# A change to a kernel

A Trainium2 kernel in raw Bass. Each change is traced through the code before it is run; then its result is given, and at the end why.

## The inputs

From the reference program:

~~~python
kernel_name = 'mk_prb_d2_jaxref_r4_36f51a'
~~~

The reference program's inputs, by name, type and shape:

~~~text
L0_attn_x: float32 [1, 2048, 512]
L0_attn_wq: float32 [512, 512]
L0_attn_wk: float32 [512, 128]
L0_attn_wv: float32 [512, 128]
L0_attn_wo: float32 [512, 512]
L0_ffn_W_up: float32 [2048, 512]
L0_ffn_W_gate: float32 [2048, 512]
L0_ffn_W_down: float32 [512, 2048]
L1_attn_Wq: float32 [512, 512]
L1_attn_bq: float32 [512]
L1_attn_Wk: float32 [512, 512]
L1_attn_bk: float32 [512]
L1_attn_Wv: float32 [512, 512]
L1_attn_bv: float32 [512]
L1_attn_Wg: float32 [512, 512]
L1_attn_bg: float32 [512]
L1_ffn_Wa: float32 [512, 1536]
L1_ffn_Wp: float32 [512, 512]
L1_ffn_w_std: float32 [16]
L1_ffn_w_rec: float32 [16]
~~~

## The kernel

This version passes the check below. Parts that the changes do not touch are left out, as marked.

~~~python
from contextlib import ExitStack
import numpy as np
import concourse.bass as bass
from concourse import mybir
F32 = mybir.dt.float32
F32R = mybir.dt.float32r
ALU = mybir.AluOpType
ACT = mybir.ActivationFunctionType
AX = mybir.AxisListType
P = 128
TOK = 2048
DIM = 512
KT = DIM // P
# ... lines 14 to 16 left out
NCH = TOK // CH
TPC = CH // P
# ... lines 19 to 23 left out
ATTN0 = dict(HG=4, KH=1, VH=1, DH=16, VW=32, SCALE=16 ** -0.5, GROUPS=8, HALVES=2)
ATTN1 = dict(HG=2, KH=2, VH=2, DH=32, VW=32, SCALE=32 ** -0.5, GROUPS=8)
# ... lines 26 to 28 left out
def layernorm_steps(c, X, xh, xl, xc, sq, std, rstd, mean, var, ones_mean, eps, S):
# ... lines 30 to 66 left out
    def act_high(act):
        act.wait_ge(S["scaled"], c + 1)
        act.activation(xh[:, :, chunk(c)], xc[:, :, :], ACT.Copy).then_inc(S["high"], 1)
# ... lines 70 to 75 left out
def product(pe, out, wh, wl, xh, xl):
    for k in range(KT):
        pe.matmul(out, wh(k), xh(k), start=k == 0, stop=False)
        pe.matmul(out, wh(k), xl(k), start=False, stop=False)
# ... lines 80 to 82 left out
def project0(nc, keep, done_with, A, X, xh, xl, ones_mean, eps, D):
    with ExitStack() as ctx:
# ... lines 85 to 91 left out
        COLS = QK0 + P
# ... lines 93 to 97 left out
        wh, wl = sb("wh", [P, KT, COLS], F32R), sb("wl", [P, KT, COLS], F32R)
# ... lines 99 to 106 left out
        parts = sb("parts", [P, 3, 8])
# ... lines 108 to 112 left out
        w_in = [sem(f"w_in{k}") for k in range(KT)]
        w_high, w_low = sem("w_high"), sem("w_low")
# ... lines 115 to 132 left out
        for n, (c, j) in enumerate(tiles):
# ... lines 134 to 143 left out
        def _(sp):
            def load_rope(c):
                sp.dma_start(rope[c % 2][:, :, :], D["rope"][:, :, chunk(c)]).then_inc(rope_in[c % 2], 16)
            for c in range(NCH):
                sp.dma_start(X[:, :, chunk(c)], D["x"].rearrange("(k p) n -> p k n", p=P)[:, :, chunk(c)])\
                    .then_inc(S["x_in"][c], 16)
                for k in ([2 * c, 2 * c + 1] if c < 2 else []):
                    if k >= 2:
                        sp.wait_ge(w_low, k - 1)
                    sp.dma_start(w_raw[k % 2][:, :], D["w0"][k * P:(k + 1) * P, :]).then_inc(w_in[k], 16)
# ... lines 154 to 157 left out
            for n, (c, j) in enumerate(tiles):
                b = n % NO
                sp.wait_ge(low_done, n + 1)
                for s, t in enumerate((oh[b], ol[b])):
# ... lines 162 to 189 left out
        def _(pe):
            L = [layernorm_steps(c, X, xh, xl, xc, sq, std, rstd, mean, var, ones_mean, eps, S) for c in range(NCH)]
            def project_pair(c, p):
# ... lines 193 to 195 left out
                for i in range(2):
                    cols = slice((2 * p + i) * P, (2 * p + i + 1) * P)
                    mm = product(pe, pair[n % 2][:, i, :], lambda k: wh[:, k, cols], lambda k: wl[:, k, cols],
# ... lines 199 to 202 left out
            pe.wait_ge(w_low, KT)
            for c in range(NCH):
# ... lines 205 to 214 left out
                for t in range(TPC):
                    cols = slice(c * CH + t * P, c * CH + (t + 1) * P)
                    mm = product(pe, ps_v[:, t, :], lambda k: xh[:, k, cols], lambda k: xl[:, k, cols],
                                 lambda k: wh[:, k, QK0:], lambda k: wl[:, k, QK0:])
                mm.then_inc(v_done, 1)
        @block.scalar
        def _(act):
# ... lines 222 to 224 left out
            def abs_piece(n):
                act.wait_ge(piece_in[n % 2], 16 * (n // 2 + 1))
                act.activation(piece[n % 2][:, :], piece[n % 2][:, :], ACT.Abs,
                               accum_out=parts[:, n // 8, n % 8:n % 8 + 1]).then_inc(summed, 1)
# ... lines 229 to 231 left out
            def high(n):
# ... lines 233 to 235 left out
                act.activation(oh[n % NO][:, :], rot[n % 2][:, :], ACT.Copy).then_inc(high_done, 1)
# ... lines 237 to 239 left out
            for k in range(KT):
                act.wait_ge(w_in[k], 16)
                act.activation(wh[:, k, :], w_raw[k % 2][:, :], ACT.Copy).then_inc(w_high, 1)
# ... lines 243 to 268 left out
        def _(dve):
            L = [layernorm_steps(c, X, xh, xl, xc, sq, std, rstd, mean, var, ones_mean, eps, S) for c in range(NCH)]
            def rotate(c, p):
# ... lines 272 to 290 left out
                for i, (q, op) in enumerate(outs):
# ... lines 292 to 296 left out
            for k in range(KT):
                dve.wait_ge(w_high, k + 1)
                dve.tensor_tensor(wl[:, k, :], w_raw[k % 2][:, :], wh[:, k, :].bitcast(F32), ALU.subtract)\
                    .then_inc(w_low, 1)
# ... lines 301 to 314 left out
                if more:
                    L[c + 1]["low"](dve)
                rotate(c, 2)
                dve.wait_ge(v_done, c + 1)
                if c >= 2:
                    dve.wait_ge(v_out[c % 2], 16)
                dve.tensor_copy(v_sb[c % 2][:, :, :, 0:16],
                                ps_v[:, :, :].rearrange("p t (j d) -> p j t d", j=8)).then_inc(v_staged, 1)
            dve.wait_ge(summed, n_pieces)
            dve.tensor_reduce(A["abs_sums"][:, :], parts[:, :, :], AX.X, ALU.add)
PASS2_STEPS = [(c, t) for c in range(NCH) for t in range(TPC * (c + 1))]
STEPS = len(PASS2_STEPS)
def first_col(c, t):
    return max(0, t - TPC * c) * P
def gathered(c, t):
    return t == TPC * c + TPC - 1
def open_col(c, t):
    return 0 if gathered(c, t) else max(0, t + 1 - TPC * c) * P
LEAD0 = 13
def attention(nc, shared, name, cfg, D, n_layer, neg_ident, mask, X, w_d):
    HG, VH, DH, VW, SCALE = (cfg[k] for k in ("HG", "VH", "DH", "VW", "SCALE"))
    GROUPS, HALVES = cfg["GROUPS"], cfg["HALVES"]
    q_d, k_d, v_d, o_d, z_d, m_d = (D[f"{x}{n_layer}"] for x in "qkvozm")
    PAIRS = HG // 2
    KC = 3 * DH
    KM = KC + 2
    ROWS = P // HALVES
    ONES0 = KC // 32 * 32
# ... lines 343 to 348 stand in the diff
    ROWS_F = HG * TPC
    ZN = HG * CH // P
    GK = GROUPS // KT
    HT = GK * HG
    RUNS = [(c, g) for c in range(NCH) for g in range(GROUPS)]
    CHUNK_BLOCKS = [[(i, kc) for i in range(TPC * c, TPC * (c + 1)) for kc in range(c + 1) if i * P > kc * CH] + [(None, c)]
                    for c in range(NCH)]
    BLOCKS = [(b, i, kc, p) for b, (c, g) in enumerate(RUNS) for i, kc in CHUNK_BLOCKS[c] for p in range(PAIRS)]
    FIRST_BLOCK, LAST_BLOCK = {}, {}
    for n, (b, i, kc, p) in enumerate(BLOCKS):
        FIRST_BLOCK.setdefault(b, n)
        LAST_BLOCK[b] = n
    STEP_LIST = [(b, t) for b, (c, g) in enumerate(RUNS) for t in range(TPC * (c + 1))]
    STEPS0 = len(STEP_LIST)
    FIRST_STEP = [STEP_LIST.index((b, 0)) for b in range(len(RUNS))]
    LAST_STEP = {(FIRST_STEP + [STEPS0])[b + 1] - 1: b for b in range(len(RUNS))}
    PHASE = [FIRST_STEP[c * GROUPS] for c in range(NCH)] + [STEPS0]
    FLIP_AT = {LAST_BLOCK[b] + 1 + 2 * PAIRS: b for b in range(len(RUNS))}
    Z_OUT = Z_DELAY + 1
# ... lines 368 to 373 stand in the diff
        c = sum(s >= at for at in PHASE[1:NCH])
        done = (s - PHASE[c]) / (PHASE[c + 1] - PHASE[c])
        ahead = LEAD0 + TPC * (c + done if c < NCH - 1 else c)
        return int(PAIRS * (s + 1 + ahead))
    LAST_TICK = max(FLIP_AT)
    TICKS = {-1: range(0, PAIRS * LEAD0)}
    for s in range(STEPS0):
        TICKS[s] = range(TICKS[s - 1].stop, max(TICKS[s - 1].stop, issued(s)))
    SLOT = {}
    for s in range(-1, STEPS0):
        for n in TICKS[s]:
            if n in FLIP_AT:
                SLOT["flip", FLIP_AT[n]] = len(SLOT)
            if n < len(BLOCKS):
                SLOT["max", n] = len(SLOT)
        if s in OUT_STEP:
            SLOT["out", OUT_STEP[s]] = len(SLOT)
    with ExitStack() as ctx:
        def sb(n, shape, dt=F32):
            return ctx.enter_context(nc.sbuf_tensor(f"{name}_{n}", shape, dt))
        def psum(n, shape):
            return ctx.enter_context(nc.psum_tensor(f"{name}_{n}", shape, F32))
        def sem(n):
            return shared(f"at_{n}")
        k_st = sb("k", [P, GROUPS, TOK], F32R)
        v_st = sb("v", [P, GROUPS, QT, VW])
        q_st = [sb(f"q{i}", [P, HG // HALVES, CH], F32R) for i in range(NQ)]
        ex = [sb(f"ex{i}", [P, 2, CH]) for i in range(NE)]
# ... lines 402 to 404 left out
        rows = [sb(f"rows{i}", [ROWS_F, 2, P], F32R) for i in range(2)]
        z = [sb(f"z{i}", [P, ZN]) for i in range(NZ)]
        zr = [sb(f"zr{i}", [P, ZN]) for i in range(NZ)]
        low_k, low_q = [sb(f"low_{n}", [P, TPC, P // HALVES], F32R) for n in "kq"]
        o_raw, z_raw = sb("o_raw", [P, CH]), sb("z_raw", [P, CH])
        oh, ol = sb("oh", [P, KT, CH], F32R), sb("ol", [P, KT, CH], F32R)
        wh, wl = sb("wh", [P, KT, DIM], F32R), sb("wl", [P, KT, DIM], F32R)
        ps_1 = [psum(f"ps_1{i}", [P, 2, CH]) for i in range(2)]
        ps_s = [psum(f"ps_s{i}", [P, CH]) for i in range(3)]
        ps_o = psum("ps_o", [P, CH])
        blank, part_init = sem("blank"), sem("part_init")
        k_in, v_in = [sem(f"k_in{i}") for i in range(NCH + 1)], [sem(f"v_in{c}") for c in range(NCH)]
        q_in = [sem(f"q_in{i}") for i in range(NQ)]
        scores1, taken1 = sem("scores1"), sem("taken1")
        part_max, row_high = sem("part_max"), sem("row_high")
        rows_out = [sem(f"rows_out{i}") for i in range(2)]
        rows_in = [sem(f"rows_in{i}") for i in range(NQ)]
        scores2, exp_done, pv_done = sem("scores2"), sem("exp_done"), sem("pv_done")
        staged = sem("staged")
        stored = [sem(f"stored{i}") for i in range(2)]
        z_in = [sem(f"z_in{i}") for i in range(NZ)]
        z_out = [sem(f"z_out{i}") for i in range(NZ)]
        inverse = sem("inverse")
        w_in, w_high, w_low = [sem(f"w_in{i}") for i in range(2)], sem("w_high"), sem("w_low")
        raw_in, normed, o_high, o_low = sem("raw_in"), sem("normed"), sem("o_high"), sem("o_low")
        part_out, last_out = sem("part_out"), sem("last_out")
        K_LOADS = 16 * 3 * HALVES
        FIRST_G = 2
# ... lines 433 to 440 stand in the diff
                        r0 = e * ROWS + n * DH
                        sp.dma_start(k_st[r0:r0 + DH, g0:g1, chunk(c)].bitcast(F32),
                                     k_d[part, g0:g1].rearrange("g r n -> r g n")[:, :, chunk(c)]).then_inc(landed, 16)
            def load_q(b):
                c, g = RUNS[b]
                q_heads = q_d[:, g * HG:(g + 1) * HG].rearrange("s (p e) r n -> e s r p n", e=HALVES)
                for n, part in enumerate((0, 0, 1)):
                    for e in range(HALVES):
                        r0 = e * ROWS + n * DH
                        sp.dma_start(q_st[b % NQ][r0:r0 + DH, :, :].bitcast(F32), q_heads[e, part][:, :, chunk(c)])\
                            .then_inc(q_in[b % NQ], 16)
            def load_v(c):
                sp.dma_start(v_st[:, :, TPC * c:TPC * (c + 1), :].rearrange("p g t w -> p g (t w)"),
                             v_d.rearrange("g p f -> p g f")[:, :, TPC * VW * c:TPC * VW * (c + 1)]).then_inc(v_in[c], 16)
            def put_rows(f):
                c, g = RUNS[f]
                sp.wait_ge(taken1, SLOT["flip", f] + 1)
                sp.dma_start(m_d[f].rearrange("s r q -> r s q"), rows[f % 2][:, :, :].bitcast(F32))\
                    .then_inc(rows_out[f % 2], 16)
                sp.wait_ge(rows_out[f % 2], 16 * (f // 2 + 1))
                m_half = m_d[f].rearrange("s (p e i) q -> e s p (i q)", p=HG // HALVES, e=HALVES)
                for e in range(HALVES):
                    r0 = e * ROWS + KC
                    sp.dma_start(q_st[f % NQ][r0:r0 + 2, :, :].bitcast(F32), m_half[e]).then_inc(rows_in[f % NQ], 16)
            def store(b):
                c, g = RUNS[b]
                sp.wait_ge(staged, b + 1)
                sp.dma_start(o_d[g * HG:(g + 1) * HG, :, chunk(c)].rearrange("h r n -> (h r) n"), o_sb[b % 2][:, :])\
                    .then_inc(stored[b % 2], 16)
            def load_sums(b):
                c, g = RUNS[b]
                sp.wait_ge(stored[b % 2], 16 * (b // 2 + 1))
                if b >= NZ:
                    sp.wait_ge(inverse, b - NZ + 1)
                src = o_d[g * HG:(g + 1) * HG, VD, chunk(c)].rearrange("h (m n) -> h m n", n=ZN)
                sp.dma_start(z[b % NZ][:, :], src).then_inc(z_in[b % NZ], 16)
            def store_sums(b):
                c, g = RUNS[b]
                sp.wait_ge(inverse, b + 1)
                sp.dma_start(z_d.rearrange("(g h) (c m n) -> g c h m n", h=HG, c=NCH, n=ZN)[g, c], zr[b % NZ][:, :])\
                    .then_inc(z_out[b % NZ], 16)
            def load_output(c, k):
                last = c * GROUPS + GK * (k + 1) - 1
                for b in range(last - GK + 1, last + 1):
                    sp.wait_ge(z_out[b % NZ], 16 * (b // NZ + 1))
                if c * KT + k > 0:
                    sp.wait_ge(o_low, c * KT + k)
                else:
                    sp.wait_ge(w_low, KT)
                sp.dma_start(o_raw[:, :], o_d[k * HT:(k + 1) * HT, 0:VD, chunk(c)]).then_inc(raw_in, 16)
                sp.dma_start(z_raw[:, :], z_d[k * HT:(k + 1) * HT, chunk(c)].unsqueeze(1).to_broadcast([HT, VD, CH]))\
                    .then_inc(raw_in, 16)
            load_q(0)
# ... lines 494 to 522 stand in the diff
                    store_sums(LAST_STEP[s - Z_OUT])
                if s in PREP_AT:
                    load_output(*PREP_AT[s])
            for b in range(2):
                sp.wait_ge(stored[b], 16 * len(RUNS) // 2)
            for b in range(NZ):
                sp.wait_ge(z_out[b], 16 * len(RUNS) // NZ)
        @block.gpsimd
        def _(pool):
            n = 0
            for c in range(NCH):
                for e in range(HALVES):
                    if c == 0 and e == 0:
                        continue
                    if n > 0:
                        pool.wait_ge(blank, n + 1)
                    r0 = e * ROWS + ONES0
                    pool.memset(k_st[r0:r0 + 32, :, chunk(c)].bitcast(F32), 1.0).then_inc(blank, 1)
                    n += 1
            pool.wait_ge(blank, NCH * HALVES)
            for j in range(NCH * KT):
                k = j % KT
                pool.wait_ge(raw_in, 32 * (j + 1))
                pool.tensor_tensor(o_raw[:, :], o_raw[:, :], z_raw[:, :], ALU.mult).then_inc(normed, 1)
                pool.wait_ge(o_high, j + 1)
                pool.tensor_tensor(ol[:, k, :], o_raw[:, :], oh[:, k, :].bitcast(F32), ALU.subtract).then_inc(o_low, 1)
        @block.scalar
        def _(act):
            def stage(b):
                act.wait_ge(pv_done, FIRST_STEP[b] + TPC * (RUNS[b][0] + 1))
# ... lines 553 to 573 stand in the diff
                    unit = s * PAIRS + h // 2
                    act.wait_ge(scores2, n + 1)
                    if h % 2 == 0 and unit >= NE:
                        act.wait_ge(pv_done, (unit - NE) // PAIRS + 1)
                    act.activation(ex[unit % NE][:, h % 2, off:CH], ps_s[n % 3][:, off:CH], ACT.Exp, scale=SCALE)\
                        .then_inc(exp_done, 1)
            stage(len(RUNS) - 1)
            for s in range(STEPS0, STEPS0 + PREP + 5):
                if s - 4 in PREP_AT:
                    high(*PREP_AT[s - 4])
        @block.tensor
        def _(pe):
            def max_scores(n):
                b, i, kc, p = BLOCKS[n]
                c, g = RUNS[b]
                q, m = q_st[b % NQ], SLOT["max", n]
                if n == FIRST_BLOCK[b]:
                    pe.wait_ge(q_in[b % NQ], K_LOADS * (b // NQ + 1))
                    if b == 0:
                        pe.wait_ge(k_in[NCH], K_LOADS)
                    elif b == FIRST_G:
                        pe.wait_ge(k_in[0], K_LOADS)
                    elif g == 0:
                        pe.wait_ge(k_in[c], K_LOADS)
                if m >= 2:
                    pe.wait_ge(taken1, m - 1)
                if i is not None:
                    w = min(CH, i * P - kc * CH)
                    for e in (1, 0):
                        h = 2 * p + e
                        r0, cols = h % HALVES * ROWS, slice(i * P - c * CH, (i + 1) * P - c * CH)
                        mm = pe.matmul(ps_1[m % 2][:, e, 0:w], q[r0:r0 + KC, h // HALVES, cols],
                                       k_st[r0:r0 + KC, g, kc * CH:kc * CH + w], start=True, stop=True)
                else:
                    for j in range(TPC):
                        for e in (1, 0):
                            h = 2 * p + e
                            r0, tile = h % HALVES * ROWS, slice(j * P, (j + 1) * P)
                            pe.matmul(ps_1[m % 2][:, e, tile], q[r0:r0 + KC, h // HALVES, tile],
                                      k_st[r0:r0 + KC, g, c * CH + j * P:c * CH + (j + 1) * P], start=j == 0, stop=False)
                    sel = mask["q"][0]
                    for part in range(HALVES):
                        for e in (1, 0):
                            r0 = (2 * p + e) % HALVES * ROWS
                            cols = ps_1[m % 2][:, e, :].rearrange("p (j s k) -> p s j k", j=TPC, s=HALVES)[:, part]
                            mm = pe.matmul(cols, sel[r0:r0 + ROWS, part, :], low_q[r0:r0 + ROWS, :, :],
                                           start=False, stop=part == HALVES - 1)
                mm.then_inc(scores1, 1)
            def flip(f):
                m = SLOT["flip", f]
                pe.wait_ge(part_max, f + 1)
# ... lines 625 to 630 stand in the diff
                pe.matmul(out, wh[:, k, cols], ol[:, k, :], start=False, stop=False)
                return pe.matmul(out, wl[:, k, cols], oh[:, k, :], start=False, stop=stop)
            def output(c, m):
                slot = SLOT["out", (c, m)]
                if (c, m) == (0, 0):
                    pe.wait_ge(w_low, KT)
                pe.wait_ge(o_low, KT * (c + 1))
                pe.wait_ge(taken1, slot - 1)
                for k in range(KT):
                    mm = add_k(ps_1[slot % 2][:, 0, :], c, k, m, k == 0, k == KT - 1)
                mm.then_inc(scores1, 1)
            def scores(s, h):
                b, t = STEP_LIST[s]
                c, g = RUNS[b]
                n = s * HG + h
                off = open_col(c, t)
                r0 = h % HALVES * ROWS
                if n >= 3:
                    pe.wait_ge(exp_done, n - 2)
                pe.matmul(ps_s[n % 3][:, off:CH], k_st[r0:r0 + KM, g, t * P:(t + 1) * P],
                          q_st[b % NQ][r0:r0 + KM, h // HALVES, off:CH], start=True, stop=True).then_inc(scores2, 1)
            def scores_gathered(s, p):
                b, t = STEP_LIST[s]
                c, g = RUNS[b]
                n = s * HG + 2 * p
                if n >= 2:
                    pe.wait_ge(exp_done, n - 1)
                for j in range(TPC):
                    for e in range(2):
                        h = 2 * p + e
                        r0, tile = h % HALVES * ROWS, slice(j * P, (j + 1) * P)
                        pe.matmul(ps_s[(n + e) % 3][:, tile], k_st[r0:r0 + KM, g, c * CH + j * P:c * CH + (j + 1) * P],
                                  q_st[b % NQ][r0:r0 + KM, h // HALVES, tile], start=j == 0, stop=False)
                sel = mask["k"][0]
                for part in range(HALVES):
                    for e in range(2):
                        r0 = (2 * p + e) % HALVES * ROWS
                        cols = ps_s[(n + e) % 3][:, :].rearrange("p (j s q) -> p s j q", j=TPC, s=HALVES)[:, part]
                        mm = pe.matmul(cols, sel[r0:r0 + ROWS, part, :], low_k[r0:r0 + ROWS, :, :],
                                       start=False, stop=part == HALVES - 1)
                        if part == HALVES - 1:
                            mm.then_inc(scores2, 1)
            def times_v(s, c0, c1):
                b, t = STEP_LIST[s]
                c, g = RUNS[b]
                if gathered(c, t):
                    parts = [(TPC * c + j, slice(j * P, (j + 1) * P)) for j in range(c0 // P, c1 // P)]
                else:
                    parts = [(t, slice(max(c0, open_col(c, t)), c1))]
                if parts[0][1].start >= c1:
                    return
                if (g, t) == (0, 0):
                    pe.wait_ge(v_in[c], 16)
                pe.wait_ge(exp_done, (s + 1) * HG)
                if t == 0 and b > 0:
                    pe.wait_ge(staged, b)
                first = t == 0 and (c0 == 0 or open_col(c, t) >= c0)
                for tile, cols in parts:
                    for h in range(HG):
                        mm = pe.matmul(ps_o[h * CT:h * CT + VW, cols], v_st[:, g, tile, :],
                                       ex[(s * PAIRS + h // 2) % NE][:, h % 2, cols],
                                       start=first, stop=gathered(c, t) and cols.stop == CH)
                if c1 == CH:
                    mm.then_inc(pv_done, 1)
            def spin(out, count):
                for _ in range(count):
                    pe.matmul(out, mask["k"][0][:, 0, :], k_st[:, 0, 0:CH], start=True, stop=True)
            pe.wait_ge(part_init, 4)
            for n in TICKS[-1]:
                if n in FLIP_AT:
                    flip(FLIP_AT[n])
                max_scores(n)
                if n >= TICKS[-1].stop - 4:
# ... lines 704 to 710 stand in the diff
                    pe.wait_ge(rows_in[b % NQ], 16 * HALVES * (b // NQ + 1))
                ticks = TICKS[s]
                for p in range(PAIRS):
                    mine = ticks[len(ticks) * p // PAIRS:len(ticks) * (p + 1) // PAIRS]
                    if gathered(c, t):
                        scores_gathered(s, p)
                    else:
                        scores(s, 2 * p)
                    for n in mine:
                        if n in FLIP_AT:
                            flip(FLIP_AT[n])
                        if n < len(BLOCKS):
                            max_scores(n)
                    if not gathered(c, t):
                        scores(s, 2 * p + 1)
                    if s > 0:
                        times_v(s - 1, p * CH // PAIRS, (p + 1) * CH // PAIRS)
                if s in OUT_STEP:
                    output(*OUT_STEP[s])
                if s in PART_STEP:
                    k, m = PART_STEP[s]
                    if m == 0:
                        pe.wait_ge(o_low, KT * (NCH - 1) + k + 1)
                    if (k, m) == (0, 0):
                        pe.wait_ge(taken1, len(SLOT))
                    add_k(ps_1[m // 2][:, m % 2, :], NCH - 1, k, m, k == 0, False)
            times_v(STEPS0 - 1, 0, CH)
            pe.wait_ge(o_low, KT * NCH)
            for m in range(KT):
                add_k(ps_1[m // 2][:, m % 2, :], NCH - 1, KT - 1, m, False, True).then_inc(last_out, 1)
        @block.vector
        def _(dve):
            dve.memset(k_st[ONES0:ONES0 + 32, :, chunk(0)].bitcast(F32), 1.0).then_inc(blank, 1)
            for part in mx_part:
                dve.memset(part[:, :, :, :], NEG).then_inc(part_init, 1)
# ... lines 746 to 749 left out
            def maxima(n):
                b, i, kc, p = BLOCKS[n]
                c, g = RUNS[b]
# ... lines 753 to 756 left out
                bank, part = ps_1[m % 2], mx_part[b % 2]
                if i is not None:
                    w = min(CH, i * P - kc * CH)
                    dve.tensor_reduce(part[:, 2 * p:2 * p + 2, i - TPC * c, kc], bank[:, :, 0:w], AX.X, ALU.max).then_inc(taken1, 1)
                else:
                    dve.tensor_reduce(part[:, 2 * p:2 * p + 2, :, NCH],
                                      bank[:, :, :].rearrange("p e (j k) -> p e j k", j=TPC), AX.X, ALU.max).then_inc(taken1, 1)
            def whole_max(b, n):
                c, g = RUNS[b]
# ... lines 766 to 768 left out
            def take_rows(f):
                m = SLOT["flip", f]
                high, low = rows[f % 2][:, 0, :], rows[f % 2][:, 1, :]
                bank = ps_1[m % 2][0:ROWS_F, 0, 0:P]
                dve.wait_ge(scores1, m + 1)
                if f >= 2:
                    dve.wait_ge(rows_out[f % 2], 16 * (f // 2))
                dve.tensor_copy(high, bank).then_inc(row_high, 1)
                dve.wait_ge(row_high, f + 1)
                dve.tensor_tensor(low, bank, high.bitcast(F32), ALU.subtract).then_inc(taken1, 1)
            def add_output(c, m):
                slot = SLOT["out", (c, m)]
                dve.wait_ge(scores1, slot + 1)
                dve.tensor_tensor(X[:, m, chunk(c)], X[:, m, chunk(c)], ps_1[slot % 2][:, 0, :], ALU.add)\
                    .then_inc(taken1, 1)
            def invert(b):
                dve.wait_ge(z_in[b % NZ], 16 * (b // NZ + 1))
                if b >= NZ:
                    dve.wait_ge(z_out[b % NZ], 16 * (b // NZ))
                dve.reciprocal(zr[b % NZ][:, :], z[b % NZ][:, :]).then_inc(inverse, 1)
            def low_weight(k):
                dve.wait_ge(w_high, k + 1)
                dve.tensor_tensor(wl[:, k, :], (o_raw, z_raw)[k % 2][:, :], wh[:, k, :].bitcast(F32), ALU.subtract)\
                    .then_inc(w_low, 1)
            for s in range(-1, STEPS0 + Z_DELAY + 1):
                for n in TICKS.get(s, ()):
                    if n in FLIP_AT:
                        take_rows(FLIP_AT[n])
                    if n < len(BLOCKS):
                        maxima(n)
                        b = BLOCKS[n][0]
                        if LAST_BLOCK[b] == n:
# ... lines 801 to 809 stand in the diff
                dve.wait_ge(last_out, m + 1)
                last = dve.tensor_tensor(X[:, m, chunk(NCH - 1)], X[:, m, chunk(NCH - 1)], ps_1[m // 2][:, m % 2, :], ALU.add)
            last.then_inc(part_out, 1)
            dve.wait_ge(part_out, 1)
def attention_two(nc, shared, name, cfg, D, n_layer, neg_ident, mask):
    HG, DH, SCALE, GROUPS = (cfg[k] for k in ("HG", "DH", "SCALE", "GROUPS"))
    q_d, k_d, v_d, o_d, s_d, z_d, m_d = (D[f"{x}{n_layer}"] for x in "qkvoszm")
    LEAD1 = 24
    KC = 3 * DH
    KM = KC + 2
    OR = HG * DH
    NS = 3
    NE = 8
    NZ = 4
    Z_AFTER, Z_LOAD, Z_DELAY = 6, 12, 22
    ROWS_F = HG * TPC
    ZN = HG * CH // P
    BLOCKS = [(g, i, kc) for g in range(GROUPS) for i in range(QT) for kc in range(i // TPC + 1)]
    LAST_BLOCK = {(g, i // TPC): n for n, (g, i, kc) in enumerate(BLOCKS)}
    FLIP_AT = {n + 3: f for f, n in enumerate(sorted(LAST_BLOCK.values()))}
    STEP_LIST = [(g, c, t) for g in range(GROUPS) for c, t in PASS2_STEPS]
    LAST_STEP = {s: (g, c) for s, (g, c, t) in enumerate(STEP_LIST) if t == TPC * c + TPC - 1}
    SUMS_AT = {s + Z_AFTER + LEAD1: g * NCH + c for s, (g, c) in LAST_STEP.items()}
    END = len(STEP_LIST) + Z_AFTER
    def entry(n):
        return min(n, len(BLOCKS)) + sum(at <= n for at in FLIP_AT) + sum(at <= n for at in SUMS_AT)
    def flip_entry(n):
        return min(n, len(BLOCKS)) + sum(at <= n for at in FLIP_AT) - 1 + sum(at < n for at in SUMS_AT)
# ... lines 838 to 842 left out
    with ExitStack() as ctx:
# ... lines 844 to 863 left out
        ps_1 = [psum(f"ps_1{i}", [P, HG, CH]) for i in range(2)]
        ps_s = [psum(f"ps_s{i}", [P, CH]) for i in range(3)]
        ps_o = psum("ps_o", [P, CH])
        blank, part_init = sem("blank"), sem("part_init")
        landed, v_landed = [sem(f"landed{i}") for i in range(NS)], [sem(f"v_landed{i}") for i in range(NS)]
# ... lines 869 to 880 left out
        PIECES = 7
# ... lines 882 to 884 left out
        def _(sp):
            def load(g, pieces):
# ... lines 887 to 890 left out
                for n, (k_part, q_part) in enumerate(((0, 0), (1, 0), (0, 1))):
                    part = slice(n * DH, (n + 1) * DH)
                    moves.append((k_st[s][part].bitcast(F32), k_heads[k_part]))
                    moves.append((q_st[s][part].bitcast(F32), q_heads[q_part]))
                for n in pieces:
                    if n < PIECES - 1:
                        sp.dma_start(*moves[n]).then_inc(landed[s], 16)
                    else:
                        sp.dma_start(v_st[s][:, :, :, :].rearrange("p h t w -> p (h t w)"), v_d[g]).then_inc(v_landed[s], 16)
            def put_rows(f, n):
# ... lines 901 to 903 left out
                for part in range(2):
                    sp.dma_start(m_d[f, part], rows[b][part][:, :].bitcast(F32)).then_inc(rows_out[b], 16)
# ... lines 906 to 932 left out
            for s in range(-1, len(STEP_LIST) + Z_DELAY + 2):
# ... lines 934 to 937 left out
                if 0 <= s and g < GROUPS and at in range(0, 2 * PIECES, 2):
# ... lines 939 to 949 left out
            for b in range(2):
                sp.wait_ge(stored[b], 16 * NCH * GROUPS // 2)
            for b in range(NZ):
                sp.wait_ge(z_out[b], 16 * NCH * GROUPS // NZ)
        @block.gpsimd
        def _(pool):
# ... lines 956 to 968 left out
            for s, (g, c, t) in enumerate(STEP_LIST):
# ... lines 970 to 981 left out
            join(GROUPS - 1, NCH - 1)
        @block.scalar
        def _(act):
            def take_o(g, c, d, odd):
# ... lines 986 to 991 left out
                part, tile = (ps_o[OR:P, c0:CH], o_odd[j % 2]) if odd else (ps_o[0:OR, :], o_even[j % 2])
                act.activation(tile[:, c0:CH], part, ACT.Copy).then_inc(taken_o, 1)
            for s, (g, c, t) in enumerate(STEP_LIST):
                off = first_col(c, t)
                for h in range(HG):
# ... lines 997 to 1002 left out
                    act.activation(ex[s % NE][:, h, off:CH], ps_s[n % 3][:, off:CH], ACT.Exp, scale=SCALE)\
# ... lines 1004 to 1006 left out
            for odd in range(2):
                take_o(GROUPS - 1, NCH - 1, len(STEP_LIST) // 2 - 1, odd)
        @block.tensor
        def _(pe):
            sel, low_q = mask["q"]
            sel, low_k = mask["k"]
            def max_scores(n):
# ... lines 1014 to 1017 left out
                if (i, kc) == (0, 0):
                    pe.wait_ge(landed[s], LOADS * (g // NS + 1))
# ... lines 1020 to 1022 left out
                for h in range(HG):
                    mm = pe.matmul(ps_1[m % 2][:, h, 0:w], q_st[s][0:KC, h, i * P:(i + 1) * P],
                                   k_st[s][0:KC, h, kc * CH:kc * CH + w], start=True, stop=not diagonal)
                    if diagonal:
                        mm = pe.matmul(ps_1[m % 2][:, h, w - P:w], sel[:, 0, :], low_q[:, :], start=False, stop=True)
                mm.then_inc(scores1, 1)
            def flip(n):
# ... lines 1030 to 1032 left out
                pe.matmul(ps_1[m % 2][0:ROWS_F, 0, 0:P], mx[f % 2][:, :, :].rearrange("p h i -> p (h i)"),
                          neg_ident[:, :], start=True, stop=True).then_inc(scores1, 1)
            def sums(n):
# ... lines 1036 to 1040 left out
                for h in range(HG):
                    mm = pe.matmul(ps_1[m % 2][h * DH:(h + 1) * DH, 0, :], one[:, :], acc[j % 2][h][:, :],
                                   start=True, stop=True)
                mm.then_inc(scores1, 1)
            def scores(s, h):
# ... lines 1046 to 1051 left out
                mm = pe.matmul(ps_s[n % 3][:, off:CH], k_st[st][0:KM, h, t * P:(t + 1) * P],
                               q_st[st][0:KM, h, c * CH + off:(c + 1) * CH], start=True, stop=not diagonal)
                if diagonal:
                    mm = pe.matmul(ps_s[n % 3][:, off:off + P], sel[:, 0, :], low_k[:, :], start=False, stop=True)
# ... lines 1056 to 1079 left out
            def spin(count, out):
                for _ in range(count):
                    pe.matmul(out, sel[:, 0, :], k_st[0][:, 0, 0:CH], start=True, stop=True)
            pe.wait_ge(blank, NS)
            for n in slots(-1):
                entries(n)
                spin(2, ps_s[0][:, :])
            for s, (g, c, t) in enumerate(STEP_LIST):
# ... lines 1088 to 1099 left out
        def _(dve):
# ... lines 1101 to 1103 left out
            def maxima(n):
# ... lines 1105 to 1108 left out
                dve.tensor_reduce(mx_part[:, :, i, kc], ps_1[m % 2][:, :, 0:w], AX.X, ALU.max).then_inc(taken1, 1)
# ... lines 1110 to 1114 left out
            def take_rows(n):
                f, m = FLIP_AT[n], flip_entry(n)
                high, low = rows[f % 2]
                bank = ps_1[m % 2][0:ROWS_F, 0, 0:P]
# ... lines 1119 to 1124 left out
            def take_sums(n):
# ... lines 1126 to 1129 left out
                dve.tensor_copy(z_sb[j % 2][:, :], ps_1[m % 2][0:OR, 0, :]).then_inc(taken1, 1)
# ... lines 1131 to 1163 left out
def ternary_mlp(nc, keep, done_with, A, X, xh, xl, ones_mean, D):
    with ExitStack() as ctx:
# ... lines 1166 to 1221 left out
        def _(pe):
# ... lines 1223 to 1225 left out
            def up_gate(q, b, c, e):
                n = c * ET + e
                cols = slice(e * P, (e + 1) * P)
                for i, (bank, free, done) in enumerate(((ps_u, silu_done, up_done), (ps_g, hid_done, gate_done))):
# ... lines 1230 to 1245 left out
            with pe.Fori(0, QUARTERS // 2) as it:
                for b in range(2):
# ... lines 1248 to 1250 left out
                    for n, (c, e) in enumerate(steps):
# ... lines 1252 to 1256 left out
        def _(act):
            act.sem_inc(silu_done, LEAD)
            act.wait_ge(scale, 4)
            with act.Fori(0, QUARTERS // 2) as it:
                for b in range(2):
                    q = it * 2 + b
                    for n in range(STEPS_Q):
# ... lines 1264 to 1270 left out
                        act.activation(hh[n % 2][:, :], hid[n % 2][:, :], ACT.Copy).then_inc(high_done, 1)
# ... lines 1272 to 1319 left out
def project_out(nc, shared, name, heads, X, o_d, z_d, w_d, y_d):
    with ExitStack() as ctx:
# ... lines 1322 to 1327 left out
        wh, wl = sb("wh", [P, KT, DIM], F32R), sb("wl", [P, KT, DIM], F32R)
# ... lines 1329 to 1333 left out
        w_in, w_high, w_low = sem("w_in"), sem("w_high"), sem("w_low")
# ... lines 1335 to 1341 left out
        def _(sp):
            sp.dma_start(w_raw[:, :, :], w_d.rearrange("(k p) n -> p k n", p=P)).then_inc(w_in, 16)
# ... lines 1344 to 1357 left out
        def _(act):
            act.wait_ge(w_in, 16)
            act.activation(wh[:, :, :], w_raw[:, :, :], ACT.Copy).then_inc(w_high, 1)
            for c in range(NCH):
# ... lines 1362 to 1364 left out
                act.activation(oh[c % 2][:, :, :], o[c % 2][:, :, :], ACT.Copy).then_inc(high_done, 1)
        @block.vector
        def _(dve):
# ... lines 1368 to 1370 left out
            dve.wait_ge(w_high, 1)
            dve.tensor_tensor(wl[:, :, :], w_raw[:, :, :], wh[:, :, :].bitcast(F32), ALU.subtract).then_inc(w_low, 1)
# ... lines 1373 to 1382 left out
        def _(pe):
            pe.wait_ge(w_low, 1)
            for c in range(NCH):
# ... lines 1386 to 1388 left out
                for m in range(KT):
                    cols = slice(m * P, (m + 1) * P)
                    mm = product(pe, ps[:, c % 2, m, :], lambda k: wh[:, k, cols], lambda k: wl[:, k, cols],
                                 lambda k: oh[c % 2][:, k, :], lambda k: ol[c % 2][:, k, :])
                mm.then_inc(y_done, 1)
def gated_cumsum(nc, keep, X, xh, xl, ones_mean, eps, D):
    with ExitStack() as ctx:
# ... lines 1396 to 1401 left out
        MAPS = 4
# ... lines 1403 to 1406 left out
        PIECES = MAPS * 2
        w_raw = [sb(f"w_raw{i}", [P, HK, DIM]) for i in range(2)]
        wh, wl = sb("wh", [P, MAPS, KT, DIM], F32R), sb("wl", [P, MAPS, KT, DIM], F32R)
# ... lines 1410 to 1422 left out
        w_in = [sem(f"w_in{i}") for i in range(PIECES)]
        w_high, w_low = sem("w_high"), sem("w_low")
# ... lines 1425 to 1434 left out
        def _(sp):
            for n in range(PIECES):
                j, k0 = n // 2, n % 2 * HK
                if n >= 2:
                    sp.wait_ge(w_low, n - 1)
                sp.dma_start(w_raw[n % 2][:, :, :], D["wl1"][j, k0 * P:(k0 + HK) * P, :].rearrange("(k p) n -> p k n", p=P))\
                    .then_inc(w_in[n], 16)
# ... lines 1442 to 1444 left out
        def _(pe):
# ... lines 1446 to 1452 left out
            for n, (c, m) in enumerate(units):
# ... lines 1454 to 1458 left out
                for j in range(MAPS):
                    freed(n * MAPS + j)
                    if n == 0:
                        pe.wait_ge(w_low, 2 * (j + 1))
                    product(pe, bank[(n * MAPS + j) % NB][:, :], lambda k: wh[:, j, k, cols],
# ... lines 1464 to 1468 left out
        def _(act):
            L = [layernorm_steps(c, X, xh, xl, xc, sq, std, rstd, mean, var, ones_mean, eps, S) for c in range(NCH)]
            for n in range(PIECES):
# ... lines 1472 to 1478 left out
                act.wait_ge(w_in[n], 16)
                act.activation(wh[:, j, k0:k0 + HK, :], w_raw[n % 2][:, :, :], ACT.Copy).then_inc(w_high, 1)
            act.wait_ge(bias_in, 16)
            for n, (c, m) in enumerate(units):
# ... lines 1483 to 1499 left out
        def _(dve):
# ... lines 1501 to 1503 left out
            for n in range(PIECES):
# ... lines 1505 to 1511 left out
                dve.wait_ge(w_high, n + 1)
                dve.tensor_tensor(wl[:, j, k0:k0 + HK, :], w_raw[n % 2][:, :, :], wh[:, j, k0:k0 + HK, :].bitcast(F32),
                                  ALU.subtract).then_inc(w_low, 1)
            dve.wait_ge(ready, 2)
            dve.wait_ge(bias_in, 16)
            for n, (c, m) in enumerate(units):
# ... lines 1518 to 1541 left out
        def _(pool):
            for n, (c, m) in enumerate(units):
# ... lines 1544 to 1550 left out
def project1(nc, keep, reused, xh, xl, D):
    with ExitStack() as ctx:
# ... lines 1553 to 1558 left out
        H, DH, TAIL = 16, 32, 8
        NO, NB = 4, 4
        w = [sb(f"w{i}", [P, KT, DIM]) for i in range(3)]
        wh = [sb(f"wh{i}", [P, KT, DIM], F32R) for i in range(3)]
# ... lines 1563 to 1573 left out
        w_in = [sem(f"w_in{i}") for i in range(3)]
# ... lines 1575 to 1579 left out
        w_high, w_low = sem("w_high"), sem("w_low")
# ... lines 1581 to 1588 left out
        def _(sp):
# ... lines 1590 to 1592 left out
            for i in (2, 0, 1):
                sp.dma_start(w[i][:, :, :], D["wa"].rearrange("(k p) n -> p k n", p=P)[:, :, i * DIM:(i + 1) * DIM])\
                    .then_inc(w_in[i], 16)
# ... lines 1596 to 1600 left out
            for n, (i, m, c) in enumerate(tiles):
                b = n % NO
                for s, (t, ready) in enumerate(((oh[b], high_done), (ol[b], low_done))):
# ... lines 1604 to 1612 left out
        def _(act):
            act.wait_ge(w_in[2], 16)
            act.activation(wh[2][:, :, :], w[2][:, :, :], ACT.Copy).then_inc(w_high, 1)
            act.wait_ge(prep, 1)
            act.activation(roots[:, :, :], clipped[:, :, :], ACT.Sqrt).then_inc(rooted, 1)
            for t in range(QT):
                if t == QT // 2:
                    act.wait_ge(tails, 6)
                    for i in range(2):
                        act.activation(wh[i][:, :, :], w[i][:, :, :], ACT.Copy).then_inc(w_high, 1)
# ... lines 1623 to 1625 left out
                act.activation(v_sb[t % 2][:, :, :], v_bank[t % 2][:, :].rearrange("p (h d) -> p h d", h=H), ACT.Copy)\
                    .then_inc(v_staged, 1)
            for n in range(len(tiles)):
# ... lines 1629 to 1631 left out
                act.activation(oh[n % NO][:, :], bank[n % NB][:, :], ACT.Copy).then_inc(high_done, 1)
        @block.vector
        def _(dve):
            def low(i):
                dve.tensor_tensor(wl[i][:, :, :], w[i][:, :, :], wh[i][:, :, :].bitcast(F32), ALU.subtract)\
                    .then_inc(w_low, 1)
            dve.wait_ge(w_high, 1)
# ... lines 1639 to 1650 left out
            for i in range(2):
                dve.wait_ge(w_in[i], 16)
# ... lines 1653 to 1656 left out
            for j, (i, mask) in enumerate(((0, stay), (1, swap), (1, stay), (0, swap))):
# ... lines 1658 to 1663 left out
            for i in range(2):
                dve.wait_ge(w_high, i + 2)
# ... lines 1666 to 1671 left out
        def _(pe):
            pe.wait_ge(w_low, 1)
            for t in range(QT):
# ... lines 1675 to 1677 left out
                product(pe, v_bank[t % 2][:, :], lambda k: xh[:, k, cols], lambda k: xl[:, k, cols],
                        lambda k: wh[2][:, k, :], lambda k: wl[2][:, k, :]).then_inc(v_mapped, 1)
            for n, (i, m, c) in enumerate(tiles):
                if n % (KT * NCH) == 0:
                    pe.wait_ge(w_low, i + 2)
# ... lines 1683 to 1685 left out
                product(pe, bank[n % NB][:, :], lambda k: wh[i][:, k, cols], lambda k: wl[i][:, k, cols],
                        lambda k: xh[:, k, chunk(c)], lambda k: xl[:, k, chunk(c)]).then_inc(mapped, 1)
def build(nc, D):
    def scratch(name, shape):
        D[name] = nc.dram_tensor(name, shape, F32, kind="Internal").ap()
    for n, cfg in enumerate((ATTN0, ATTN1)):
        G, HG = cfg["GROUPS"], cfg["HG"]
# ... lines 1693 to 1697 left out
    scratch("o0", (ATTN0["GROUPS"] * ATTN0["HG"], P // ATTN0["HG"], TOK))
    scratch("o1", (ATTN1["GROUPS"] * P // 2, TOK))
    scratch("s1", (ATTN1["GROUPS"] * ATTN1["HG"], TOK))
    with ExitStack() as keep, ExitStack() as ctx:
# ... lines 1702 to 1714 left out
        after, before = sb("mask_after", [P, P], F32R), sb("mask_before", [P, P], F32R)
# ... lines 1716 to 1719 left out
        with ExitStack() as first:
            tiles = (sel, after, before, sel_k, sel_q, half_k, half_q)
            raw = [first.enter_context(nc.sbuf_tensor(f"raw_mask{i}", t.shape, F32)) for i, t in enumerate(tiles)]
# ... lines 1723 to 1740 left out
            def _(pool):
# ... lines 1742 to 1755 left out
                for n, (t, op, fill, base, width, step) in enumerate(shapes):
# ... lines 1757 to 1821 left out
~~~

## The check

Each version is built for the chip and then run in the instruction-level simulator with its race detector on. The run must end, and the outputs must be finite and agree with the reference within bounds. A version can fail by a data race, a semaphore race, a deadlock, NaN or inf, wrong values, a read of memory that it has not written, or a refusal by the build. The simulator fills memory that was never written with NaN and refuses most reads of bytes that still belong to an earlier tile.

## Change 1, to the kernel above

~~~diff
--- before.py
+++ after.py
@@ -343,6 +343,8 @@
     CT = P // HG
     VD = CT // 2
     NQ = 5
+    WARM = (8, 10, 3, 0)
+    SPIN = 4
     NE = 6
     NZ = 4
     Z_LOAD, Z_DELAY = 4, 10
@@ -368,6 +370,8 @@
     PREP = Z_OUT + 3
     PREP_AT = {FIRST_STEP[c * GROUPS + GK * (k + 1) - 1] + TPC * (c + 1) - 1 + PREP: (c, k)
                for c in range(NCH) for k in range(KT)}
+    K_STEP = {PHASE[c - 1] + 1 + 2 * n: (c, n) for c in range(1, NCH) for n in range(4)}
+    W_STEP = {4 + 3 * k: k for k in range(KT)}
     OUT_STEP = {PHASE[c + 1] + PREP + 6 + 2 * m: (c, m) for c in range(NCH - 1) for m in range(KT)}
     PART_STEP = {STEPS0 - 12 + KT * k + m: (k, m) for k in range(KT - 1) for m in range(KT)}
     def issued(s):
@@ -433,8 +437,9 @@
         block = ctx.enter_context(nc.Block())
         @block.sync
         def _(sp):
-            def load_k(c, g0, g1, landed):
-                for n, part in enumerate((0, 1, 0)):
+            def load_k(c, g0, g1, landed, parts=range(3)):
+                for n in parts:
+                    part = (0, 1, 0)[n]
                     for e in range(HALVES):
                         if n == 2 and e == 0:
                             sp.wait_ge(blank, 2 * (c + 1))
@@ -494,29 +499,32 @@
             load_k(0, 0, FIRST_G, k_in[NCH])
             load_q(1)
             load_k(0, FIRST_G, GROUPS, k_in[0])
-            for b in range(2, NQ):
+            for b in range(2, NQ - 1):
                 load_q(b)
-            load_v(0)
-            load_k(1, 0, GROUPS, k_in[1])
-            load_v(1)
-            for k in range(KT):
-                if k >= 2:
-                    sp.wait_ge(w_low, k - 1)
-                sp.dma_start((o_raw, z_raw)[k % 2][:, :], w_d[k * P:(k + 1) * P, :]).then_inc(w_in[k % 2], 16)
             for s in range(-1, STEPS0 + PREP + 1):
                 for n in TICKS.get(s, ()):
                     if n in FLIP_AT:
                         put_rows(FLIP_AT[n])
+                if s == -1:
+                    load_v(0)
+                    load_q(NQ - 1)
                 if s - 1 in LAST_STEP and LAST_STEP[s - 1] + NQ < len(RUNS):
                     b = LAST_STEP[s - 1]
                     sp.wait_ge(scores2, s * HG)
                     load_q(b + NQ)
                 if s - 2 in LAST_STEP:
                     store(LAST_STEP[s - 2])
-                if s - 1 in (PHASE[1], PHASE[2]):
-                    c = PHASE.index(s - 1) + 1
-                    load_k(c, 0, GROUPS, k_in[c])
-                    load_v(c)
+                if s in K_STEP:
+                    c, n = K_STEP[s]
+                    if n < 3:
+                        load_k(c, 0, GROUPS, k_in[c], [n])
+                    else:
+                        load_v(c)
+                if s in W_STEP:
+                    k = W_STEP[s]
+                    if k >= 2:
+                        sp.wait_ge(w_low, k - 1)
+                    sp.dma_start((o_raw, z_raw)[k % 2][:, :], w_d[k * P:(k + 1) * P, :]).then_inc(w_in[k % 2], 16)
                 if s - Z_LOAD in LAST_STEP:
                     load_sums(LAST_STEP[s - Z_LOAD])
                 if s - Z_OUT in LAST_STEP:
@@ -553,21 +561,23 @@
                 if b >= 2:
                     act.wait_ge(stored[b % 2], 16 * (b // 2))
                 act.activation(o_sb[b % 2][:, :], ps_o[:, :], ACT.Copy).then_inc(staged, 1)
+            def high_weight(k):
+                act.wait_ge(w_in[k % 2], 16 * (k // 2 + 1))
+                act.activation(wh[:, k, :], (o_raw, z_raw)[k % 2][:, :], ACT.Copy).then_inc(w_high, 1)
             def high(c, k):
                 j = c * KT + k
                 act.wait_ge(normed, j + 1)
                 if c > 0:
                     act.wait_ge(scores1, SLOT["out", (c - 1, KT - 1)] + 1)
                 act.activation(oh[:, k, :], o_raw[:, :], ACT.Copy).then_inc(o_high, 1)
-            for k in range(KT):
-                act.wait_ge(w_in[k % 2], 16 * (k // 2 + 1))
-                act.activation(wh[:, k, :], (o_raw, z_raw)[k % 2][:, :], ACT.Copy).then_inc(w_high, 1)
             for s, (b, t) in enumerate(STEP_LIST):
                 c, g = RUNS[b]
                 if s - 2 in LAST_STEP:
                     stage(LAST_STEP[s - 2])
                 if s - 4 in PREP_AT:
                     high(*PREP_AT[s - 4])
+                if s - 2 in W_STEP:
+                    high_weight(W_STEP[s - 2])
                 off = open_col(c, t)
                 for h in range(HG):
                     n = s * HG + h
@@ -625,6 +635,7 @@
                 pe.wait_ge(taken1, m - 1)
                 pe.matmul(ps_1[m % 2][0:ROWS_F, 0, 0:P], mx[f % 2][:, :, :].rearrange("p h i -> p (h i)"),
                           neg_ident[:, :], start=True, stop=True).then_inc(scores1, 1)
+                spin(ps_1[m % 2][:, 1, :], WARM[RUNS[f][0]])
             def add_k(out, c, k, m, start, stop):
                 cols = slice(m * P, (m + 1) * P)
                 pe.matmul(out, wh[:, k, cols], oh[:, k, :], start=start, stop=False)
@@ -704,7 +715,7 @@
                     if n == TICKS[-1].stop - 4:
                         pe.wait_ge(blank, 2)
                         pe.wait_ge(k_in[0], K_LOADS)
-                    spin(ps_s[0][:, :], 3)
+                    spin(ps_s[0][:, :], SPIN)
             for s, (b, t) in enumerate(STEP_LIST):
                 c, g = RUNS[b]
                 if t == 0:
@@ -801,9 +812,8 @@
                             whole_max(b, n)
                 if s in OUT_STEP:
                     add_output(*OUT_STEP[s])
-                if s == -1:
-                    for k in range(KT):
-                        low_weight(k)
+                if s - 3 in W_STEP:
+                    low_weight(W_STEP[s - 3])
                 if s - Z_DELAY in LAST_STEP:
                     invert(LAST_STEP[s - Z_DELAY])
             for m in range(KT):
~~~

### Trace

1. The hunks in order:
   - New constants `WARM` and `SPIN`.
   - `K_STEP` and `W_STEP` tables.
   - `load_k` gains `parts`, touching `k_st`, `k_in`, `blank`.
   - SP prologue shrinks. `load_v(0)` and `load_q(4)` move behind the flips of s = -1; k/v chunks 1..3 follow `K_STEP`; weights to `o_raw`/`z_raw` follow `W_STEP`.
   - ACT weight copies move into the step loop at s-2.
   - `flip` adds `spin` into `ps_1[m % 2][:, 1, :]`.
   - Prologue spin count goes from 3 to `SPIN` = 4.
   - DVE `low_weight` moves from s = -1 to s-3.

2. Numbers. With CH = 512, NCH = 4 and TPC = 4, `ps_1` takes 2x2 banks, `ps_s` 3 and `ps_o` 1, which is 8 banks. HG = 4, PAIRS = 2, HALVES = 2, ROWS = 64, KC = 48, KM = 50, ONES0 = 32. `PHASE` = [0, 32, 96, 192, 320]. Blocks per run are 8, 16, 24, 32. `TICKS[-1]` = 0..25. In phase 0, `issued(s)` = int(28 + 2.25 s). `FLIP_AT` = {12: 0, 20: 1, 28: 2, 36: 3, ...}.

3. Spin in `flip`, destination. Can it overwrite scores that DVE still reads? `pe.wait_ge(taken1, m - 1)` stands before the flip matmul, so entries 0..m-2 are taken, and m-2 is the last user of this `ps_1` tile. Entry m-1 lies in the other tile, in other banks. `take_rows` reads `ps_1[m % 2][0:ROWS_F, 0, 0:P]`, which is bank 0 of the pair; spin writes bank 1. DVE reading and PE writing therefore meet in different banks, which the Trainium skill's PSUM page allows.

4. Spin has no increment of its own. Who touches bank 1 next? Entry m+2 on PE writes it, and DVE reads only after that entry's `scores1`. The skill's TensorE page states that matmuls start and complete in program order, so the spins are over by then. A later max entry opens with `start=True` in each e bank (for the diagonal, at j == 0), which clears the bank's written-bits, so stale products cannot be added. `output` uses only bank 0. `PART_STEP` at (0, 0) waits `taken1` for all of `SLOT`, and c = 3 spins 0 times. This access closes.

5. Spin's operands. `mask["k"][0][:, 0, :]` is already read by the old spin. `k_st[:, 0, 0:CH]` is all 128 partitions, including rows 48..63 and 112..127, which only memsets write. The first flip is at n = 12, while `pe.wait_ge(blank, 2)` stands at n = 22. Is the early read covered? At n = 0, b == 0, PE waits `k_in[NCH]` >= 96. Those 96 include the n == 2 loads, issued behind `sp.wait_ge(blank, 2)`. The increments of `blank` that can make 2 are DVE's memset of rows 32..63 and Pool's first memset of rows 96..127, since Pool's next memset itself waits for 2. So the memsets precede the DMAs, and the DMAs precede PE's wait. Chunks c >= 1 have their ones rows covered through the same chain by `k_in[c]`. Later DMAs write columns from 512 up or groups from 2 up, never group 0 columns 0..511. `spin` is defined later in the same function but before any call, so the name resolves.

6. `load_k` with `[n]`. Three calls of two DMAs give 32 each, 96 in all = `K_LOADS`. Only the full 96 is waited. The n = 2 call keeps `blank` >= 2(c+1); Pool's memset chain needs nothing from SP, so that wait ends.

7. Is each k chunk in time, without a cycle? The first block of c = 1 is n = 64. 28 + 2.25 s passes 64 at s = 17, while SP issues at s = 1, 3, 5. c = 2 starts at n = 192, near s = 76; loads go out at 33, 35, 37. c = 3 starts at n = 384, near s = 168; loads go out at 97, 99, 101. v goes out at 7, 39, 103 for use from steps 32, 96, 192. SP's earlier waits at those steps concern flips of ticks up to the same s, so none depends on the loads.

8. `load_q(4)` and `load_v(0)`. SP first does `put_rows(0)` and `put_rows(1)`, which need flips at n = 12 and 20. PE blocks up to n = 25 belong to b <= 3, and q0..q3 are loaded beforehand. `k_in[0]` for b = 2 is too. Run 4 begins at n = 32, in `TICKS[3]`, after SP's s = -1. `v_in[0]` is needed by `times_v(0)` in step 1. No cycle. `rows_in` for run 4 goes to rows 48 and 49, other partitions than q's loads.

9. Weight pipeline. `W_STEP` = {4: 0, 7: 1, 10: 2, 13: 3}; ACT copies at 6, 9, 12, 15; DVE subtracts at 7, 10, 13, 16.
   - k = 0: SP issues at s = 4 after flips up to n = 36 and `scores2` >= 16 (step 3 complete). ACT at 6 waits `w_in[0]` >= 16.
   - k = 1: SP at 7 has passed `store(0)` at 5, which needs ACT's `stage(0)` at s = 5, and `load_sums(0)`, which needs a finished store. ACT at 9 does `stage(1)` first, then waits `w_in[1]` >= 16.
   - k = 2: SP at 10 waits `w_low` >= 1 from DVE's s = 7. At s = 9 SP's `store(1)` needs ACT's s = 9, which needs only SP's s = 7.
   - k = 3: SP at 13 waits `w_low` >= 2 from DVE's s = 10. `store(2)` there needs ACT's s = 13, beyond ACT's wait at 12, which SP's s = 10 satisfies.
   
   Every wait points to an earlier step, so no ring forms.

10. Could DVE stalling in `low_weight` hold PE, and PE hold ACT or SP in turn? DVE at s = 13 needs ACT's s = 12, which needs SP's s = 10, which needs ticks up to 10 and `w_low` 1. DVE handles those ticks before its s = 13. The same holds at 7, 10 and 16. `invert(0)` at s = 13 needs `load_sums(0)` from SP's s = 7.

11. Buffer reuse. The second DMA into `o_raw` follows `w_low` >= 1, which follows `w_high` >= 1, so both readers are finished. `w_in[0]` therefore reaches 32 only after its first wait was met. The first `load_output` falls at 4 + 3 + 14 = 21 and still waits `w_low` >= KT; DVE finishes that at 16. `output(0, 0)` at step 52 waits `w_low` KT too. Pool touches `o_raw` only after `raw_in`.

12. The removed prologue blocks took their waits with them, but each wait returns inside `high_weight`, `low_weight` or the `W_STEP` branch. SP's `b`, `c`, `n`, `k` are locals reassigned before use, so no index leaks. `K_STEP` and `W_STEP` both contain 7; the branches are independent.

13. Weighing. No step found a fault. The riskiest new access is the n = 12 spin reading the ones rows of `k_st` ahead of PE's explicit `blank` wait; `sp.wait_ge(blank, 2 * (c + 1))` with PE's `k_in[NCH]` wait closes it. The spin's writes are closed by `pe.wait_ge(taken1, m - 1)`. The forecast is that the version passes.

Verdict before the run: it passes the check (chance of passing: 88 in 100).

### Result

The version passed the check.

## Why change 1 passed

A near version deadlocked:

~~~text
DeadlockException: Deadlock detected!
simulate(): machine quiescent with 57 timeline(s) still parked — deadlock:
  core 0 I-16719: parked on SemWait { wait: SyncWait { sync_type: semaphore, id: 173, ant_name: Some("at_scores1"), wait_mode: sem_ge_imm, wait_value: Some(91), wait_reg: None }, receive_overhead_ns: 7 }
  core 0 I-3171: parked on SemWait { wait: SyncWait { sync_type: semaphore, id: 202, ant_name: Some("at_w_low"), wait_mode: sem_ge_imm, wait_value: Some(4), wait_reg: None }, receive_overhead_ns: 0 }
[cut]
~~~

From that version to this one:

~~~diff
--- before.py
+++ after.py
@@ -344,5 +344,5 @@
     VD = CT // 2
     NQ = 5
-    WARM = (0, 0, 0, 0)
+    WARM = (8, 10, 3, 0)
     SPIN = 4
     NE = 6
@@ -372,5 +372,5 @@
                for c in range(NCH) for k in range(KT)}
     K_STEP = {PHASE[c - 1] + 1 + 2 * n: (c, n) for c in range(1, NCH) for n in range(4)}
-    W_STEP = {10 + 4 * k: k for k in range(KT)}
+    W_STEP = {4 + 3 * k: k for k in range(KT)}
     OUT_STEP = {PHASE[c + 1] + PREP + 6 + 2 * m: (c, m) for c in range(NCH - 1) for m in range(KT)}
     PART_STEP = {STEPS0 - 12 + KT * k + m: (k, m) for k in range(KT - 1) for m in range(KT)}
~~~

The weight loads must be issued on SP before SP reaches the first `load_output`, which holds `sp.wait_ge(w_low, KT)`. `PREP_AT` puts that at 4 + 3 + 14 = 21. `W_STEP = {4 + 3 * k: k for k in range(KT)}` gives 4, 7, 10, 13, and DVE subtracts at 7, 10, 13, 16. All four increments come from loads already issued.

The near version had 10, 14, 18, 22. At step 21 SP waited for four increments, but the fourth load stood one step later on the same queue. `w_low` stops at 3, which fits the printed `at_w_low` wait for 4; I-3171 is likely SP.

The other printed wait fits by count. ACT stops at step 24 in the copy of weight 3 (22 + 2), so `exp_done` stays at 96. PE in step 24 issues its ticks, then needs 97. Ticks to step 24 are 82 blocks and 8 flips, 90 entries, so DVE at step 25 likely waits for `at_scores1` 91.

`WARM` was all zero there, so the spins in `flip` played no part; the prologue spins ran in both versions. The rule comes from the code: one queue issues in order, and a wait cannot be met by work behind it. The message fits it, though it does not name the queue.

On a chip. No chip run of this version is shown, and a pass in the simulator leaves that open.

The trace in hindsight. The forecast was right. Step 11 decided it: 4 + 3 + 14 = 21 against DVE finishing at 16; step 13 named a different access as riskiest.

Step 9 is false in "SP at 7 has passed `store(0)` at 5 ... and `load_sums(0)`": at 7 the `W_STEP` branch precedes `load_sums`. It is false again in "Every wait points to an earlier step": SP's `store(1)` at 9 needs ACT's `stage(1)` at 9, and `store(2)` at 13 needs 13; still acyclic.

Step 8's "rows 48 and 49" omits 112 and 113; `load_q` writes 0..47 and 64..111, so the partitions stay apart.

Step 7 is false in "SP's earlier waits at those steps concern flips of ticks up to the same s": at 5, `store(0)` stands before the `K_STEP` branch and waits for `staged`. That wait needs ACT's `stage(0)`, which needs none of the loads of chunks 1 to 3, so the conclusion stands at 5.

The pass settles, in the simulator, the doubts over the early spin and ring-free waits.

To carry over. When loads move from a prologue into a step loop, compute the step of the last moved load and of the first wait on the same queue that needs its result; the load must be issued first.
